# A change to a kernel

A Trainium2 kernel in raw Bass. Each change is traced through the code before it is run; then its result is given, and at the end why.

## The inputs

From the reference program:

~~~python
kernel_name = 'mk_lm_tower_d2_tok_ids512_r4_522131'
~~~

The reference program's inputs, by name, type and shape:

~~~text
x: int32 [64, 256]
L0_tok_weight: float32 [8000, 128]
L0_attn_Wqkv: float32 [384, 128]
L0_attn_temperature: float32 [8, 1, 1]
L0_attn_Wproj: float32 [128, 128]
L0_attn_bproj: float32 [128]
L0_ffn_W_router: float32 [128, 32]
L0_ffn_b_router: float32 [32]
L0_ffn_W_up: float32 [8, 128, 341]
L0_ffn_b_up: float32 [8, 341]
L0_ffn_W_down: float32 [32, 341, 128]
L0_ffn_b_down: float32 [32, 128]
L1_attn_Wq: float32 [128, 1024]
L1_attn_Wk: float32 [128, 1024]
L1_attn_Wv: float32 [128, 1024]
L1_attn_Wo: float32 [1024, 128]
L1_attn_bo: float32 [128]
L1_ffn_gate_w: float32 [128, 8]
L1_ffn_gate_b: float32 [8]
L1_ffn_w1: float32 [8, 128, 256]
L1_ffn_b1: float32 [8, 256]
L1_ffn_w2: float32 [8, 256, 128]
L1_ffn_b2: float32 [8, 128]
~~~

## The kernel

This version passes the check below. Parts that the changes do not touch are left out, as marked.

~~~python
from contextlib import ExitStack
import concourse.bass as bass
from concourse import mybir
F32 = mybir.dt.float32
F16 = mybir.dt.float16
F32R = mybir.dt.float32r
BF16 = mybir.dt.bfloat16
U32 = mybir.dt.uint32
U16 = mybir.dt.uint16
I32 = mybir.dt.int32
ALU = mybir.AluOpType
ACT = mybir.ActivationFunctionType
AX = mybir.AxisListType
P = 128
C = 128
NTOK = 64 * 256
NT = NTOK // P
TG = 4
# ... lines 19 to 25 left out
ROW = C + E0
# ... lines 27 to 30 left out
PORTS = ((0, 14), (14, 22), (22, 27), (27, 30), (30, 32))
NKA = 3
NK = len(PORTS)
XR, WR, YR = 11, 8, 4
REGS = [(g1 - g0) * TG * P + UT for g0, g1 in PORTS]
AREAS = [E1 * (r + UT) for r in REGS]
BASES = [sum(AREAS[:k]) for k in range(NK)]
NUNS = [2 * TG * (g1 - g0) + E1 for g0, g1 in PORTS]
# ... lines 39 to 45 left out
def portion(g):
    return [k for k, (g0, g1) in enumerate(PORTS) if g0 <= g < g1][0]
def place_steps():
    steps, at, ends, slot = [], {}, [], 0
    for k, (g0, g1) in enumerate(PORTS):
# ... lines 51 to 61 left out
    def __init__(self, eng, sem, base=0):
        self.eng, self.sem, self.base, self.n = eng, sem, base, 0
# ... lines 64 to 68 left out
def lm_tower(nc, x, L0_tok_weight, L0_attn_Wqkv, L0_attn_temperature, L0_attn_Wproj, L0_attn_bproj,
# ... lines 70 to 72 left out
    with ExitStack() as ctx:
        def sb(name, shape, dt=F32):
            return ctx.enter_context(nc.sbuf_tensor(name, shape, dt))
        def sem(name):
            return ctx.enter_context(nc.semaphore(name))
        bank = [ctx.enter_context(nc.psum_tensor(f"bank{n}", [P, 512], F32)) for n in range(8)]
        hbuf = nc.dram_tensor("hbuf", (NTOK, C), F32).ap()
        xrow = nc.dram_tensor("xrow", (NTOK, ROW), F32).ap()
# ... lines 81 to 134 left out
        xr = sb("xr", [P, 2, TG, ROW])
# ... lines 136 to 139 left out
        bproj3 = sb("bproj3", [P, TG * C], BF16)
        brout3 = sb("brout3", [P, TG * E0], BF16)
        pa = sb("pa", [P, NT, E0])
        kb = sb("kb", [P, NG * P])
        lanes = sb("lanes", [P, P])
        before = sb("before", [P, P])
        slot16 = sb("slot16", [P, CAP], F16)
        slotc = sb("slotc", [P, TG])
        junk = sb("junk", [P, NG * P], BF16)
        half16 = vo_place[:, 0:2].rearrange("p k n -> p (k n)").bitcast(U16)
        thr = sb("thr", [P, 1])
        thrh = sb("thrh", [P, 1])
        thrw = sb("thrw", [P, 2], U32)
        cand = sb("cand", [P, 2])
        keep = sb("keep", [P, 1])
        need = sb("need", [P, 1])
        cnt = sb("cnt", [P, 1])
        cnta = sb("cnta", [P, 1])
        lanesh = mtemp
        lanes16 = sb("lanes16", [P, P], BF16)
        candc = sb("candc", [P, 1])
        quota = sb("quota", [P, 1])
        diag = sb("diag", [E0, 2, E0])
        tq = sb("tq", [P, 2, E0])
        pc = sb("pc", [P, E0, P])
        xg_more = pc[:, 0:4 * TG].rearrange("p (q j) c -> p q j c", q=4)
        def xg_at(g):
            return xg[:, g % 8] if g % 8 < 4 else xg_more[:, g % 8 - 4]
        def probs_of(p):
            return xr[:, p, :, C:ROW]
        sel = sb("sel", [P, 2, P])
        cum = sb("cum", [P, 2, P])
        base = sb("base", [P, 2])
        edge = sb("edge", [P, 2])
        tab = sb("tab", [P, P + 1], F16)
        from0 = sb("from0", [P, CAP], F16)
        oneh = sb("oneh", [P, CAP], F16)
# ... lines 177 to 183 stand in the diff
        bupT = sb("bupT", [P, 3, 8])
        bupg = sb("bupg", [P, 3])
        wdn = sb("wdn", [P, 2, 3, C])
        ac = sb("ac", [P, 3, TG * P])
        gate = sb("gate", [P, 2, TG])
        ye = sb("ye", [P, 2, TG, C])
        identb = sb("identb", [P, P], BF16)
        causal = sb("causal", [P, 3 * P])
        wT = sb("wT", [P, 3, C])
        wqk = sb("wqk", [P, H1, C])
        wvo = sb("wvo", [P, H1, C])
        bo = sb("bo", [P, C])
        hx = sb("hx", [P, 2, 2, C])
        hb = sb("hb", [P, 2, 2, C])
        h3 = sb("h3", [P, 2, 2, C])
        st3 = sb("st3", [P, 2, 6])
        mv3 = sb("mv3", [P, 2, 2])
        r3 = sb("r3", [P, 3, 2])
        xn3 = sb("xn3", [P, 2, C])
        xT3 = sb("xT3", [P, 2, 2 * P])
        gT = sb("gT", [P, 2, 4 * P])
        vo = vo_place[:].rearrange("p (q j) n -> p q j n", q=2)
        nmax = sb("nmax", [P, 4, 2])
        rsum = sb("rsum", [P, 4, 2])
        rinv = sb("rinv", [P, 4, 2])
        pr_flat = pr_place[:].rearrange("p k n -> p (k n)")
        pr = pr_flat[:, 0:15 * P].rearrange("p (k n) -> p k n", k=5)
        prT = pr_flat[:, 15 * P:21 * P].rearrange("p (k n) -> p k n", k=2)
        w1s = pa[:, 0:64].rearrange("p j e -> p (j e)").rearrange("p (x f) -> p x f", x=E1)
        w2s = pa[:, 64:128].rearrange("p j e -> p (j e)").rearrange("p (x k m) -> p x (k m)", x=E1, k=2)
        gw = sb("gw", [P, E1])
        gb = sb("gb", [P, E1])
        b1n = sb("b1n", [E1, F1])
        b1T = sb("b1T", [P, E1, 2])
        which = sb("which", [P, E1])
        beforeb = sb("beforeb", [P, P], BF16)
        onesb = sb("onesb", [P, P], BF16)
# ... lines 221 to 241 left out
        padrow = sb("padrow", [P, XW])
        ends = sb("ends", [1, NK, E1], U32)
        ui = sb("ui", [P, NK], I32)
        uf = sb("uf", [P, NK])
        row0f = sb("row0f", [P, NK, E1])
        nun = sb("nun", [P, E1])
        nuni = sb("nuni", [P, E1], U32)
        cun = sb("cun", [P, E1])
        past = sb("past", [P, E1])
        ux = sb("ux", [P, 1])
        ur = sb("ur", [P, 1])
        unit_x = sb("unit_x", [P, NK], U32)
        unit_r = sb("unit_r", [P, NK], U32)
        pcf = pc[:].rearrange("p e t -> p (e t)")
        b2s = pcf[:, 3072:4096].rearrange("p (x c) -> p x c", x=E1)
        xu = kb[:, 2592:2592 + XR * XW].rearrange("p (u c) -> p u c", u=XR)
        wu = pa[:].rearrange("p j e -> p (j e)")[:, 0:6 * WB].rearrange("p (u c) -> p u c", u=6)
        wu_more = sb("wu_more", [P, 2, WB])
        xTu = pcf[:, 0:256].rearrange("p (u t) -> p u t", u=2)
        hTu = pcf[:, 256:1024].rearrange("p (u k t) -> p u k t", u=3, k=2)
        yw = pcf[:, 1024:1280].rearrange("p (u c) -> p u c", u=2)
        yu = pcf[:, 1280:1792].rearrange("p (u c) -> p u c", u=YR)
        vof = vo_place[:].rearrange("p k n -> p (k n)")
        xu_end = pr_place[:].rearrange("p k n -> p (k n)")[:, 0:ER * XW].rearrange("p (u c) -> p u c", u=ER)
        wu_end = vof[:, 0:4 * WB].rearrange("p (u c) -> p u c", u=4)
        def xu_at(t):
            return xu[:, t % XR] if t < RING else xu_end[:, (t - RING) % ER]
        def wu_at(t):
            q = t % WR if t < RING else (t - RING) % ER
            return wu[:, q] if q < 6 else wu_more[:, q - 6] if q < WR else wu_end[:, q - WR]
        zx = junk[:].bitcast(F32).rearrange("p (q j c) -> p q j c", q=2, j=TG)
        h3x = pcf[:, 2048:3072].rearrange("p (q j c) -> p q j c", q=2, j=TG)
        res = pcf[:, 3072:4096].rearrange("p (q j c) -> p q j c", q=2, j=TG)
        with ExitStack() as early:
            def sbe(name, shape):
                return early.enter_context(nc.sbuf_tensor(name, shape, F32))
            wqn = sbe("wqn", [P, H1 * C])
# ... lines 279 to 287 stand in the diff
        prep_c = sem("prep_c")
        ids_ready = sem("ids_ready")
        idst_ready = sem("idst_ready")
        gathered = [[sem(f"gathered{w}{p}") for p in range(2)] for w in range(2)]
        root_ready = sem("root_ready")
        bias_step = sem("bias_step")
        xn_ready = sem("xn_ready")
        xT_mm = sem("xT_mm")
        xT_ready = sem("xT_ready")
        kv_mm = sem("kv_mm")
        kv_ready = sem("kv_ready")
        q_mm = sem("q_mm")
        q_ready = sem("q_ready")
        kvs_mm = sem("kvs_mm")
        md_ready = sem("md_ready")
        o_mm = sem("o_mm")
        o_ready = sem("o_ready")
        oT_mm = sem("oT_mm")
        oT_ready = sem("oT_ready")
        y_mm = sem("y_mm")
        h1_ready = sem("h1_ready")
        x2_ready = sem("x2_ready")
        x2T_mm = sem("x2T_mm")
        x2T_ready = sem("x2T_ready")
        lg_mm = sem("lg_mm")
        lg_sub = sem("lg_sub")
        lg_exp = sem("lg_exp")
        p_ready = sem("p_ready")
        pa_ready = sem("pa_ready")
        pT_mm = sem("pT_mm")
        pT_ready = sem("pT_ready")
        stored = [sem(f"stored{p}") for p in range(2)]
        stored_x = [sem(f"stored_x{p}") for p in range(2)]
        dve_step = sem("dve_step")
        lanes_s = sem("lanes_s")
        pcT_mm = sem("pcT_mm")
        pc_ready = sem("pc_ready")
# ... lines 325 to 327 left out
        cnt_act_ready = sem("cnt_act_ready")
        cand_ready = sem("cand_ready")
        cnt_mm = sem("cnt_mm")
        find_step = sem("find_step")
        diag_ready = sem("diag_ready")
        tq_mm = sem("tq_mm")
        tq_ready = sem("tq_ready")
        cum_ready = sem("cum_ready")
        base_mm = sem("base_mm")
        sel_step = sem("sel_step")
        oneh_ready = sem("oneh_ready")
        tab_mm = sem("tab_mm")
        idx_ready = sem("idx_ready")
        xe_in = [sem(f"xe_in{p}") for p in range(2)]
        xeT_mm = sem("xeT_mm")
        xeT_ready = sem("xeT_ready")
        wup_in = [sem(f"wup_in{p}") for p in range(2)]
        wdn_in = [sem(f"wdn_in{p}") for p in range(2)]
        up_mm = sem("up_mm")
        ac_ready = sem("ac_ready")
        dn_mm = sem("dn_mm")
        ye_ready = sem("ye_ready")
        added = [sem(f"added{p}") for p in range(2)]
        w_c = sem("w_c")
        masks_begun = sem("masks_begun")
        mask_set = sem("mask_set")
        wT_mm = sem("wT_mm")
        wT_ready = sem("wT_ready")
        fold_mm = sem("fold_mm")
        fold_ready = sem("fold_ready")
        h2_in = [sem(f"h2_in{p}") for p in range(2)]
        hb_ready = sem("hb_ready")
        prep_step = sem("prep_step")
        xn3_ready = sem("xn3_ready")
        xT3_mm = sem("xT3_mm")
        xT3_ready = sem("xT3_ready")
        part_ready = sem("part_ready")
# ... lines 365 to 370 stand in the diff
        max_ready = sem("max_ready")
        exp_ready = sem("exp_ready")
        rinv_ready = sem("rinv_ready")
        pr_ready = sem("pr_ready")
        prT_mm = sem("prT_mm")
        prT_ready = sem("prT_ready")
        head_mm = sem("head_mm")
        h3_ready = sem("h3_ready")
        h3_out = [sem(f"h3_out{p}") for p in range(2)]
        NB = NTOK // (2 * P)
        GBANK, VBANK, SBANK, TBANK, OBANK = 0, 2, (3, 4), 5, 1
        S_LAG, N_LAG, T_LAG, O_LAG = 1, 2, 4, 5
# ... lines 383 to 388 stand in the diff
        xn4_ready = sem("xn4_ready")
        xT4_mm = sem("xT4_mm")
        xT4_ready = sem("xT4_ready")
        gate_mm = sem("gate_mm")
        lg4_ready = sem("lg4_ready")
        gap_ready = sem("gap_ready")
        gap_exp = sem("gap_exp")
        mask_ready = sem("mask_ready")
        rank_mm = sem("rank_mm")
        rank_read = sem("rank_read")
        twice = sem("twice")
        pos_ready = sem("pos_ready")
        spread = sem("spread")
        padded = sem("padded")
        table_step = sem("table_step")
        table_ready = sem("table_ready")
        xu_in = [sem(f"xu_in{q}") for q in range(WR)]
        end_in = xu_in + [sem(f"end_in{q}") for q in range(WR, ER)]
        def end_there(j):
            q = j % ER
            return 32 * (j // ER + 1 + (len(range(q, RING, WR)) if q < WR else 0))
        xy_mm = sem("xy_mm")
        xTu_ready = sem("xTu_ready")
        bundled = sem("bundled")
        yw_ready = sem("yw_ready")
        upu_mm = sem("upu_mm")
        hTu_ready = sem("hTu_ready")
        yu_ready = sem("yu_ready")
        z_out = [sem(f"z_out{q}") for q in range(YR)]
        z_in = [sem(f"z_in{p}") for p in range(2)]
        res_step = sem("res_step")
        res_ready = sem("res_ready")
        out_done = [sem(f"out_done{p}") for p in range(2)]
        BIAS_STEPS = 20
        NU = E0 // 4
        NP = NG // 2
        def portion_of(t):
            return [k for k in range(NK) if UNIT0[k] <= t < UNIT0[k + 1]][0]
# ... lines 427 to 429 left out
        U = NB * H1
# ... lines 431 to 434 left out
        for t, u in SLOT_OF.items():
            early = u - 4 if t < RING + WR else max(u - 4 - min(3, (t - RING - WR + 2) // 2), (PORTS[portion_of(t)][1] + 1) * 2 * H1 + H1 + 1)
# ... lines 437 to 457 left out
        for k, (g0, g1) in enumerate(PORTS[:-1]):
# ... lines 459 to 461 left out
        assert list(RESULT_AT.values()) == list(range(PORTS[-1][0]))
# ... lines 463 to 474 left out
        def _(sp):
# ... lines 476 to 549 left out
            def pad_regions(k):
                g1 = PORTS[k][1]
# ... lines 552 to 584 left out
            def turn_result(c):
# ... lines 586 to 588 left out
                if c < NG:
                    k = portion(c)
                    if c == PORTS[k][0]:
                        for q in range(YR):
                            sp.wait_ge(z_out[q], given(UNIT0[k + 1], q))
                        for q in range(2):
                            sp.wait_ge(h3_out[q], 16 * PORTS[k][1])
# ... lines 596 to 603 left out
            for u in range(NI * 2 * H1):
# ... lines 605 to 608 left out
                if h == 1 and n + 2 < NB:
# ... lines 610 to 612 left out
                if h == O_LAG and 1 <= n <= NB:
# ... lines 614 to 616 left out
                for k in range(NK):
                    if (i, p, h) == (PORTS[k][1] + 1, 1, 4 if k < NK - 1 else 0):
# ... lines 619 to 623 left out
            for c in range(PORTS[NK - 1][0], NG + 2):
# ... lines 625 to 628 left out
        def _(pool):
# ... lines 630 to 712 left out
            def take(e, q):
# ... lines 714 to 716 left out
                for c in range(TG):
                    pool.indirect_dma_start(out=xe[:, p, c], out_offset=None, in_=xrow,
# ... lines 719 to 780 left out
            for u in range(NI * 2 * H1):
                n, h = u // H1, u % H1
                i, p = n // 2, n % 2
                if h == 0 and n < NB:
# ... lines 785 to 800 left out
        def _(act):
            act.wait_ge(consts, 7)
            act.wait_ge(prep_t, 5)
            act.activation(ids[:], bank[0][:, 0:P], ACT.Copy).then_inc(ids_ready, 1)
            act.activation(wqkvT[:], bank[1][:, 0:3 * C], ACT.Copy).then_inc(prep_c, 1)
            act.activation(wprojT[:], bank[2][:, 0:C], ACT.Copy).then_inc(prep_c, 1)
            act.wait_ge(prep_t, 7)
            act.activation(headc[:], bank[3][:, 0:H0], ACT.Copy).then_inc(prep_c, 1)
            act.activation(mtemp[:], bank[4][:, 0:P], ACT.Copy).then_inc(prep_c, 1)
# ... lines 810 to 821 left out
            def second_turned(g, p):
                act.wait_ge(x2T_mm, g + 1)
                act.activation(x2T[:, p], bank[4 * p + 3][:, :], ACT.Copy).then_inc(x2T_ready, 1)
# ... lines 825 to 827 left out
            def probs_turned(g, p):
                act.wait_ge(pT_mm, g + 1)
                act.activation(kb[:, bass.ds(g * P, P)], bank[4 * p + 3][:, 0:P], ACT.Copy).then_inc(pT_ready, 1)
            def one(v, w):
                i = 2 * v + w
                g0, r0 = 2 * i, 2 * (i - 1)
                for p in range(2):
                    act.wait_ge(xT_mm, g0 + p + 1)
                    act.activation(xT[:, p], bank[4 * p][:, :], ACT.Copy).then_inc(xT_ready, 1)
                for p in range(2):
                    for m in range(2):
# ... lines 839 to 841 left out
                        act.activation(vv[:, p, 2 * m:2 * m + 2, 0:C], b2[:, :, C:2 * C], ACT.Copy).then_inc(kv_ready, 1)
# ... lines 843 to 857 left out
                for p in range(2):
                    act.wait_ge(oT_mm, g0 + p + 1)
                    act.activation(oT[:, p], bank[4 * p + 1][:, :], ACT.Copy).then_inc(oT_ready, 1)
# ... lines 861 to 875 left out
            for k in range(0, 8, 2):
                act.wait_ge(pcT_mm, k + 1)
                act.activation(pc[:, 4 * k:4 * k + 4], bank[k][:, :].rearrange("p (e t) -> p e t", e=4), ACT.Copy).then_inc(pc_ready, 1)
            act.wait_ge(bup_mm, 1)
            act.activation(bupT[:, 0:2], bank[1][:, 0:16].rearrange("p (k u) -> p k u", k=2), ACT.Copy).then_inc(bup_ready, 1)
            act.activation(bupT[0:FCH[2], 2], bank[1][0:FCH[2], 16:24], ACT.Copy).then_inc(bup_ready, 1)
            words = kb[:].bitcast(U16)
            act.wait_ge(pT_ready, NG)
            act.activation(half16[:, HALF:2 * HALF], words[:, 2 * HALF + 1::2], ACT.Copy).then_inc(cnt_act_ready, 1)
            act.wait_ge(cnt_act_ready, 1)
            for b in range(COUNTS - 1):
# ... lines 887 to 890 left out
                if h < H1 and part == 1:
                    act.wait_ge(wT_mm, h + 1)
                    act.activation(wT[:], bank[2][:, 0:3 * C].rearrange("p (k c) -> p k c", k=3), ACT.Copy).then_inc(wT_ready, 1)
                if 1 <= h <= H1 and part == 0:
                    act.wait_ge(fold_mm, h)
                    act.activation(wqk[:, h - 1], bank[3][:, 0:C], ACT.Copy, scale=float(C) ** -0.5).then_inc(fold_ready, 1)
                    act.activation(wvo[:, h - 1], bank[3][:, C:2 * C], ACT.Copy).then_inc(fold_ready, 1)
                if b == 3 * H1 + 1:
                    act.wait_ge(bup_mm, 2)
                    act.activation(b1T[:].rearrange("p x k -> p k x"), bank[2][:, 0:2 * E1].rearrange("p (k x) -> p k x", k=2), ACT.Copy).then_inc(b1_ready, 1)
            act.wait_ge(bup_ready, 2)
            act.wait_ge(consts, 17)
            def rows_turned(e):
                act.wait_ge(xeT_mm, e + 1)
                act.activation(xeT[:], bank[0][:, :], ACT.Copy).then_inc(xeT_ready, 1)
            def hidden(v, last):
                if not first(v):
                    act.wait_ge(ac_ready, 12 * v)
                act.activation(bupg[:, 0:2], bupT[:, 0:2, bass.ds(v, 1)].rearrange("p k a -> p (k a)"), ACT.Copy).then_inc(bup_ready, 1)
                act.activation(bupg[0:FCH[2], 2:3], bupT[0:FCH[2], 2, bass.ds(v, 1)], ACT.Copy).then_inc(bup_ready, 1)
# ... lines 911 to 924 left out
            def turned(n, p):
                act.wait_ge(xT3_mm, n + 1)
                act.activation(xT3[:, p], bank[VBANK][:, 0:2 * P], ACT.Copy)
                act.activation(x_part[0][:, p], bank[VBANK][:, 0:2 * P], ACT.Copy).then_inc(xT3_ready, 1)
            def exps(u, h):
# ... lines 930 to 932 left out
                s2 = bank[SBANK[h % 2]]
                act.activation(pr[:, u % PRN, 0:P], s2[:, 0:P], ACT.Exp, bias=nmax[:, h % 4, 0:1],
                               accum_out=rsum[:, h % 4, 0:1])
                act.activation(pr[:, u % PRN, P:3 * P], s2[:, P:3 * P], ACT.Exp, bias=nmax[:, h % 4, 1:2],
                               accum_out=rsum[:, h % 4, 1:2]).then_inc(exp_ready, 1)
                if u + 2 < NB * H1:
                    set_mask(u + 2)
            def set_mask(u):
                if u >= 2:
                    act.wait_ge(exp_ready, u - 1)
                act.activation(bank[SBANK[u % 2]][:, 0:3 * P], causal[:], ACT.Copy).then_inc(mask_set, 1)
            act.wait_ge(fold_ready, 2 * H1)
            act.activation(wqk_part[0][:], wqk[:], ACT.Copy).then_inc(part_ready, 1)
            act.activation(wvo_part[0][:], wvo[:], ACT.Copy).then_inc(part_ready, 1)
# ... lines 947 to 950 left out
            def gates_turned(g):
                act.wait_ge(xT4_mm, g + 1)
                act.activation(xT4, bank[GBANK][:, :], ACT.Copy).then_inc(xT4_ready, 1)
# ... lines 954 to 956 left out
            def unit_step(c):
                x, up, down = STEPS[c]
                act.wait_ge(xy_mm, c + 1)
                if x is not None:
                    act.activation(xTu[:, x % 2], xy_bank(c)[:, 0:P], ACT.Copy).then_inc(xTu_ready, 1)
                if down is not None:
                    if down >= 2:
                        act.wait_ge(yu_ready, down - 1)
                    act.activation(yw[:, down % 2], xy_bank(c)[:, P:2 * P], ACT.Copy, scale=xu_at(down)[:, C:C + 1])\
                        .then_inc(yw_ready, 1)
                if up is not None:
                    act.wait_ge(upu_mm, up + 1)
                    for k in range(2):
                        ins = act.activation(hTu[:, up % 3, k], up_bank(c)[:, k * P:(k + 1) * P], ACT.Relu,
                                             bias=wu_at(up)[:, F1 + 2 * C + k:F1 + 2 * C + k + 1])
                    ins.then_inc(hTu_ready, 1)
            def load_weights(t):
                q = t - RING
                k = portion_of(t)
                j = t - UNIT0[k]
                act.wait_ge(yu_ready, t - (WR if q < WR else ER) + 1)
                e = act.value_load(unit_x[j:j + 1, k:k + 1], min_val=0, max_val=E1 - 1)
                act.dma_start(wu_at(t), bundle[bass.ds(e, 1)].rearrange("a p c -> (a p) c")).then_inc(end_in[q % ER], 16)
            def heads(i):
                for p in range(2):
                    n = 2 * i + p
                    for h in range(H1):
                        u = H1 * n + h
                        if u - 1 in STEP_AT:
                            unit_step(STEP_AT[u - 1])
                        for t in LOADS.get(u, ()):
                            if t >= RING and (t - RING) % 2:
                                if t - RING < WR:
                                    act.wait_ge(head_mm, U)
                                act.wait_ge(table_ready, portion_of(t) + 1)
                                load_weights(t)
                        if (p, h) == (1, 1) and gated(i - 1):
# ... lines 994 to 1000 stand in the diff
                                .then_inc(vo_ready, 1)
                        if h == 5 and n + 1 < NB:
                            turned(n + 1, 1 - p)
                        if there(u - S_LAG):
                            exps(u - S_LAG, (h - S_LAG) % H1)
                        if (p, h) == (1, 5) and gated(i - 1):
                            gaps(i - 1)
            for i in range(NI):
                heads(i)
        @block.vector
        def _(dve):
            dve.wait_ge(w_in, 16 * 7)
            dve.tensor_copy(idrowf[:], idrow[:]).then_inc(prep_c, 1)
            dve.wait_ge(consts, 7)
            dve.tensor_scalar(headt[:], head[:], temp[:, 0:1], None, ALU.mult).then_inc(prep_c, 1)
            def stats(src, a, steps):
                for j in range(TG):
                    steps.done(dve.bn_stats(st[:, a, j], src[:, j]))
                steps.wait()
                dve.nop(nofuse=True)
                for j in range(TG):
                    ins = dve.bn_aggr(mv[:, a, j], st[:, a, j])
                steps.done(ins)
            def three_parts(row, out, width):
                low = lg[:, 0].rearrange("p j e -> p (j e)")[:, 0:width]
                part = lg[:, 1].rearrange("p j e -> p (j e)")[:, 0:width]
                cut = junk[:, 0:width]
                src = row[:]
                for k in range(3):
                    bias.done(dve.tensor_copy(cut, src))
                    bias.wait()
                    if k == 0:
                        bias.done(dve.tensor_scalar(part, cut, ident[:, 0:1], None, ALU.mult))
                    else:
                        bias.done(dve.scalar_tensor_tensor(out=part, in0=cut, scalar=ident[:, k:k + 1], in1=part, op0=ALU.mult, op1=ALU.add))
                    bias.done(dve.tensor_tensor(low, src, cut, ALU.subtract))
                    bias.wait()
# ... lines 1038 to 1077 left out
            def router_max(g, p, steps):
# ... lines 1079 to 1082 left out
                dve.tensor_tensor(lg[:, p], sums, mx[:, p].unsqueeze(2).to_broadcast([P, TG, E0]), ALU.subtract)\
# ... lines 1084 to 1185 left out
            def settle(b, bit, k0):
                for k, (c0, c1) in enumerate(PIECES):
                    dve.tensor_scalar(junk[:, c0:c1], half16[:, c0:c1], keep[:, 0:1], cand[:, k0 % 2:k0 % 2 + 1], ALU.subtract, ALU.is_ge)\
# ... lines 1189 to 1275 left out
            def gates(e, p, n, guard):
# ... lines 1277 to 1279 left out
                n.done(dve.tensor_copy(gate[:, p], xe[:, p, :, bass.ds(C + e, 1)].rearrange("p c a -> p (c a)")))
# ... lines 1281 to 1329 left out
            def prep_norm(n, p):
# ... lines 1331 to 1333 left out
                for j in range(2):
                    ins = dve.tensor_scalar(xn3[:, j], hx[:, p, j], mv3[:, j, 0:1], r3[:, 0, j:j + 1], ALU.subtract, ALU.mult)
                ins.then_inc(xn3_ready, 1)
            def maxima(u, h):
                dve.wait_ge(s_mm, u + 1)
                s2 = bank[SBANK[h % 2]]
                dve.tensor_reduce(nmax[:, h % 4, 0:1], s2[:, 0:P], AX.X, ALU.max, negate=True)
                dve.tensor_reduce(nmax[:, h % 4, 1:2], s2[:, P:3 * P], AX.X, ALU.max, negate=True).then_inc(max_ready, 1)
# ... lines 1342 to 1373 left out
            def gate_norm(g):
# ... lines 1375 to 1378 left out
                for j in range(TG):
                    ins = dve.tensor_scalar(xr4s[g % 2][:, 0, j, 0:C], hh[:, j], mv4[:, j, 0:1], r4[:, 0, j:j + 1], ALU.subtract, ALU.mult)
                ins.then_inc(xn4_ready, 1)
            def gate_logits(g):
                dve.wait_ge(gate_mm, g + 1)
                dve.tensor_tensor(lg4[:], bank[GBANK][:, 0:TG * E1].rearrange("p (j x) -> p j x", j=TG),
                                  gb[:].unsqueeze(1).to_broadcast([P, TG, E1]), ALU.add).then_inc(lg4_ready, 1)
            def gate_top(g):
# ... lines 1387 to 1397 left out
                dve.tensor_tensor(gap[:], top[:, :, 1], top[:, :, 0], ALU.subtract).then_inc(gap_ready, 1)
# ... lines 1399 to 1440 left out
            for k, (w, part) in enumerate(((wqk, wqk_part), (wvo, wvo_part))):
                dve.wait_ge(part_ready, k + 1)
                dve.tensor_tensor(part[1][:], w[:], part[0][:].bitcast(F32), ALU.subtract).then_inc(parts_split, 1)
            def split(n, p):
                dve.wait_ge(xT3_ready, n + 1)
                dve.tensor_tensor(x_part[1][:, p], xT3[:, p], x_part[0][:, p].bitcast(F32), ALU.subtract).then_inc(parts_split, 1)
# ... lines 1447 to 1459 left out
            def table(k, r):
# ... lines 1461 to 1463 left out
                if r == 0:
                    n_.done(dve.tensor_copy(ends[0:1, k], nextrow[0:1, k]))
                    n_.done(dve.tensor_tensor(nun[:], nextrow[:, k], row0f[:, k], ALU.subtract))
# ... lines 1467 to 1497 left out
                p = c % 2
                dve.wait_ge(res_ready, c)
                dve.wait_ge(z_in[p], 32 * (c // 2 + 1))
                if c >= 2:
                    dve.wait_ge(out_done[p], 16 * (c // 2))
                dve.tensor_tensor(res[:, p], zx[:, p, :, 0:C], zx[:, p, :, C:2 * C], ALU.add).then_inc(res_step, 1)
                dve.wait_ge(res_step, c + 1)
                dve.tensor_tensor(res[:, p], res[:, p], h3x[:, p], ALU.add).then_inc(res_ready, 1)
            def slots(i):
                for p in range(2):
                    n = 2 * i + p
                    for h in range(H1):
                        u = H1 * n + h
                        if h in (1, 2, 3) and n + 1 < NB:
                            root = [prep_root, 5 * (h - 1), 1, 1]
                        elif p == 0 and h in (6, 7) and gated(i - 1):
                            root = [gate_root, 7 * (h - 6), 1, 2]
                        else:
                            root = [None, 0, 0, 0]
                        def root_step(root=root):
                            for _ in range(root[2]):
                                root[0](root[1])
                                root[1] += 1
                            root[2], root[3] = root[3], root[2]
                        if (p, h) == (1, 7) and gated(i - 1):
                            gate_place(i - 1)
                        if (p, h) == (1, 3) and gated(i - 1):
                            gate_logits(i - 1)
                        root_step()
                        if there(u - N_LAG):
                            inverses(u - N_LAG, (h - N_LAG) % H1)
                        if there(u - S_LAG):
                            maxima(u - S_LAG, (h - S_LAG) % H1)
                        root_step()
                        if there(u - N_LAG):
                            norm_first(u - N_LAG, (h - N_LAG) % H1)
                        root_step()
# ... lines 1535 to 1540 stand in the diff
                        if h == 0 and n + 1 < NB:
                            prep_stats(n + 1, 1 - p, i + p)
                        if h == 3 and n + 1 < NB:
                            prep_norm(n + 1, 1 - p)
                        if h == 6 and n + 1 < NB:
                            split(n + 1, 1 - p)
                        if h == O_LAG - 1 and there(u - O_LAG):
                            finish(n - 1, 1 - p, i, p)
                        if (p, h) in GATE_SLOTS and gated(i - 1):
                            GATE_SLOTS[p, h](i - 1)
                        if u - 1 in STEP_AT:
                            unit_out(STEP_AT[u - 1])
                        for k in range(NK):
                            if i == PORTS[k][1] + 1 and p == 0 and h < TABLE_PARTS:
                                table(k, h)
                        if u - LATE in RESULT_AT and u - LATE >= U:
                            results(RESULT_AT[u - LATE])
            split(0, 0)
            GATE_SLOTS = {(0, 5): gate_stats, (0, 7): gate_norm, (1, 4): gate_top,
                          (1, 5): gate_mask, (1, 6): gate_weights}
            for i in range(NI):
                slots(i)
            for c in range(PORTS[NK - 1][0], NG):
                results(c)
        @block.tensor
        def _(pe):
            pe.wait_ge(consts, 7)
            pe.wait_ge(w_in, 16 * 7)
            pe.wait_ge(prep_c, 2)
            pe.transpose(bank[0][:, 0:P], idrowf[:], ident[:]).then_inc(prep_t, 1)
            for k in range(3):
                pe.transpose(bank[1][:, k * P:(k + 1) * P], wqkv_n[:, k], ident[:]).then_inc(prep_t, 1)
            pe.transpose(bank[2][:, 0:P], wproj_n[:], ident[:]).then_inc(prep_t, 1)
            pe.transpose(bank[3][:, 0:H0], head[:], ident[0:H0, 0:H0]).then_inc(prep_t, 1)
            pe.matmul(bank[4][:, 0:P], headt[:], head[:], start=True, stop=True).then_inc(prep_t, 1)
            pe.wait_ge(prep_c, 6)
            pe.wait_ge(bias_step, BIAS_STEPS)
# ... lines 1578 to 1585 left out
            def logits(g, p):
                pe.wait_ge(x2T_ready, g + 1)
                pe.matmul(bank[4 * p + 3][:, 0:TG * E0], onesb[:], brout3[:], start=True, stop=False, skip_group_check=True)
                for j in range(TG):
                    ins = pe.matmul(bank[4 * p + 3][:, j * E0:(j + 1) * E0], x2T[:, p, j * P:(j + 1) * P], wrout[:],
                                    start=False, stop=True, skip_group_check=True)
# ... lines 1592 to 1595 left out
            def one(v, w):
# ... lines 1597 to 1637 left out
                for p in range(2):
# ... lines 1639 to 1642 left out
                    pe.matmul(bank[4 * p + 2][:, :], onesb[:], bproj3[:], start=True, stop=False, skip_group_check=True)
# ... lines 1644 to 1646 left out
                for p in range(2):
                    pe.wait_ge(oT_ready, g0 + p + 1)
                    for j in range(TG):
                        ins = pe.matmul(bank[4 * p + 2][:, j * P:(j + 1) * P], oT[:, p, j * P:(j + 1) * P], wprojT[:],
                                        start=False, stop=True, skip_group_check=True)
# ... lines 1652 to 1674 left out
            def count(b):
                pieces = LAST_PIECES if b == COUNTS - 1 else PIECES
                for k, (c0, c1) in enumerate(pieces):
                    pe.wait_ge(cnt_ready, len(PIECES) * b + k + 1)
                    for c in range(c0, c1, P):
                        ins = pe.matmul(bank[0][:, 0:P], lanes16[:], junk[:, c:c + P], start=(c == 0), stop=(c + P == pieces[-1][1]),
                                        skip_group_check=True)
                if b < COUNTS - 1:
                    pe.wait_ge(cnt_act_ready, b + 2)
                    ins = pe.matmul(bank[0][:, 0:1], lanesh[:], cnta[:, 0:1], start=False, stop=True, skip_group_check=True)
# ... lines 1685 to 1688 left out
            for b in range(COUNTS):
# ... lines 1690 to 1695 left out
                if h < H1 and part == 0:
                    if h > 0:
                        pe.wait_ge(wT_ready, h)
                    for k, w in enumerate((wqn, wkn, wvn)):
# ... lines 1700 to 1730 left out
            def turn_rows(e, p, guard):
                pe.wait_ge(xe_in[p], guard)
                for c in range(TG):
                    ins = pe.transpose(bank[0][:, c * P:(c + 1) * P], xe[:, p, c, 0:C], ident[:])
# ... lines 1735 to 1739 left out
                    if not (last and q >= 2):
                        rows(e + 2)
                    pe.wait_ge(xeT_ready, e + 1)
                    pe.wait_ge(wup_in[p], 16 * (2 * v + q // 2 + 1))
                    for k in range(3):
                        pe.matmul(bank[1 + k][0:FCH[k], :], wup[:, p, k * P:k * P + FCH[k]], xeT[:], start=True, stop=True)\
                            .then_inc(up_mm, 1)
                    if not (last and q >= 1):
                        bases(e + 3)
                    if not (last and q == 3):
                        turn_rows(e + 1, 1 - p, 64 * (2 * v + (q + 1) // 2 + 1))
                    pe.wait_ge(ac_ready, 3 * e + 3)
                    pe.wait_ge(wdn_in[p], 48 * (2 * v + q // 2 + 1))
                    if not (first(v) and q == 0):
                        pe.wait_ge(ye_ready, e)
                    for c in range(TG):
                        for k in range(3):
                            m = FCH[k] + (k == 2)
                            ins = pe.matmul(bank[4][:, c * P:(c + 1) * P], ac[0:m, k, c * P:(c + 1) * P], wdn[0:m, p, k],
                                            start=(k == 0), stop=(k == 2))
                    ins.then_inc(dn_mm, 1)
            serve(0, False)
            for v in range(1, NU - 1):
                serve(v, False)
            serve(NU - 1, True)
            pe.wait_ge(fold_ready, 2 * H1)
            pe.wait_ge(ye_ready, E0)
            pe.wait_ge(idx_ready, E0)
            pe.wait_ge(consts4, 14 + 3 * NK)
            PARTS = ((1, 0), (0, 1), (0, 0))
            def turned(n):
                pe.wait_ge(xn3_ready, n + 1)
                if not first(n):
                    pe.wait_ge(vo_ready, 4 * n)
                for j in range(2):
                    ins = pe.transpose(bank[VBANK][:, j * P:(j + 1) * P], xn3[:, j], ident[:])
                ins.then_inc(xT3_mm, 1)
# ... lines 1777 to 1785 stand in the diff
                pe.wait_ge(pr_ready, u + 1)
                if u >= 1:
                    pe.wait_ge(prT_ready, u)
                for k in range(3):
                    ins = pe.transpose(bank[TBANK][:, k * P:(k + 1) * P], pr[:, u % PRN, k * P:(k + 1) * P], ident[:])
                ins.then_inc(prT_mm, 1)
            def sums(u, h, p, n):
                o = bank[OBANK]
                pe.wait_ge(prT_ready, u + 1)
                if h == 0:
                    pe.wait_ge(vo_ready, 4 * n + 4)
                    if n >= 1:
                        pe.wait_ge(h3_ready, n)
                v0, v1 = (vo[:, p, j, h * C:(h + 1) * C] for j in range(2))
                pe.matmul(o[:, 0:P], prT[:, h % 2, 0:P], v0, start=(h == 0), stop=False, skip_group_check=True)
                pe.matmul(o[:, P:2 * P], prT[:, h % 2, P:2 * P], v0, start=False, stop=False, skip_group_check=True)
                pe.matmul(o[:, P:2 * P], prT[:, h % 2, 2 * P:3 * P], v1, start=False, stop=(h == H1 - 1),
                          skip_group_check=True).then_inc(head_mm, 1)
            def unit_step(c):
                x, up, down = STEPS[c]
                if upto(free_at(c), 0):
                    pe.wait_ge(xTu_ready, upto(free_at(c), 0))
                if upto(free_at(c), 2):
                    pe.wait_ge(yw_ready, upto(free_at(c), 2))
                if x is not None:
                    if x < RING:
                        pe.wait_ge(xu_in[x % WR], 32 * (x // WR + 1))
                    else:
                        pe.wait_ge(end_in[(x - RING) % ER], end_there(x - RING))
                    ins = pe.transpose(xy_bank(c)[:, 0:P], xu_at(x)[:, 0:C], ident[:])
                if down is not None:
                    pe.wait_ge(hTu_ready, down + 1)
                    for k in range(2):
                        ins = pe.matmul(xy_bank(c)[:, P:2 * P], hTu[:, down % 3, k], wu_at(down)[:, F1 + k * C:F1 + (k + 1) * C],
                                        start=(k == 0), stop=(k == 1))
                ins.then_inc(xy_mm, 1)
                if up is not None:
                    pe.wait_ge(xTu_ready, up + 1)
                    if upto(free_at(c), 1):
                        pe.wait_ge(hTu_ready, upto(free_at(c), 1))
                    for k in range(2):
                        ins = pe.matmul(up_bank(c)[:, k * P:(k + 1) * P], wu_at(up)[:, k * P:(k + 1) * P], xTu[:, up % 2],
                                        start=True, stop=True)
                    ins.then_inc(upu_mm, 1)
            def slots(i):
                for p in range(2):
                    n = 2 * i + p
                    for h in range(H1):
                        u = H1 * n + h
                        if h == 0 and n < NB:
# ... lines 1836 to 1844 stand in the diff
                                pe.wait_ge(xT4_ready, i)
                            if (p, h) == (1, 4) and gated(i - 1):
                                pe.wait_ge(lg4_ready, i)
                            for k in range(2):
                                for m, (a, b) in enumerate(PARTS):
                                    ins = pe.matmul(bank[GBANK][:, k * 2 * P:(k + 1) * 2 * P], wqk_part[a][:, h + k], x_part[b][:, p],
                                                    start=(m == 0), stop=(m == 2))
                            ins.then_inc(g_mm, 1)
                        if h == 5 and n + 1 < NB:
                            turned(n + 1)
                        if there(u - S_LAG):
                            scores(u - S_LAG, (h - S_LAG) % H1, p if h >= S_LAG else 1 - p, n if h >= S_LAG else n - 1)
                        if h < 4 and n < NB:
                            if h == 0 and p == 0 and gated(i - 2):
                                pe.wait_ge(rank_read, i - 1)
                            if h > 0:
                                pe.wait_ge(vo_ready, 4 * n + h)
                            for m, (a, b) in enumerate(PARTS):
                                ins = pe.matmul(bank[VBANK][:, :], x_part[b][:, p, (h % 2) * P:(h % 2 + 1) * P],
                                                wvo_part[a][:, 4 * (h // 2):4 * (h // 2) + 4], start=(m == 0), stop=(m == 2))
                            ins.then_inc(vo_mm, 1)
                        if there(u - T_LAG):
                            turns(u - T_LAG, (h - T_LAG) % H1)
                        if there(u - O_LAG):
                            sums(u - O_LAG, (h - O_LAG) % H1, p if h >= O_LAG else 1 - p, n if h >= O_LAG else n - 1)
                        if (p, h) == (1, 6) and gated(i - 1):
                            if n + 1 < NB:
                                pe.wait_ge(xT3_ready, n + 2)
                            if n >= NB:
                                pe.wait_ge(vo_ready, 4 * NB)
                                pe.wait_ge(rank_read, i - 1)
                            gate_ranks(i - 1)
                        if u == U + H1:
                            pe.wait_ge(prT_ready, U)
                            pe.wait_ge(h3_ready, NB)
                        if u in STEP_AT:
                            unit_step(STEP_AT[u])
            def gate_turn(g):
                pe.wait_ge(xn4_ready, g + 1)
                for j in range(TG):
                    ins = pe.transpose(bank[GBANK][:, j * P:(j + 1) * P], xr4s[g % 2][:, 0, j, 0:C], ident[:])
                ins.then_inc(xT4_mm, 1)
            def gate_products(g):
                pe.wait_ge(xT4_ready, g + 1)
                for j in range(TG):
                    ins = pe.matmul(bank[GBANK][:, j * E1:(j + 1) * E1], xT4[:, j * P:(j + 1) * P], gw[:], start=True, stop=True)
# ... lines 1891 to 1924 left out
~~~

## The check

Each version is built for the chip and then run in the instruction-level simulator with its race detector on. The run must end, and the outputs must be finite and agree with the reference within bounds. A version can fail by a data race, a semaphore race, a deadlock, NaN or inf, wrong values, a read of memory that it has not written, or a refusal by the build. The simulator fills memory that was never written with NaN and refuses most reads of bytes that still belong to an earlier tile. The race detector takes semaphore waits and drains, with what follows from them, as order. Queue order serves between TensorE's matmuls and transposes, except in the row-tile case below; on another engine it does not order a compute instruction's write after an earlier compute instruction's read, whatever the distance. It also counts as data races, when nothing orders them, two engines on one PSUM bank and 32-partition quadrant, reads included; two matmuls from different row tiles of one tiling mode into one bank and quadrant; and two Pool instructions in which different Q7 cores both read or both write the same 16 partitions, the cores being counted from each operand's start partition. A wait on an engine's compute instruction covers its earlier compute instructions. Most reads of SBUF or PSUM bytes last written under another tensor's name are refused, padding included.

## Change 1, to the kernel above

~~~diff
--- before.py
+++ after.py
@@ -177,7 +177,6 @@
         tbase = sb("tbase", [P, TG])
         cnt4 = sb("cnt4", [P, TG])
         idx = sb("idx", [P, 4, TG], U32)
-        xe = sb("xe", [P, 2, TG, ROW])
         xeT = sb("xeT", [P, TG * P])
         wup = sb("wup", [P, 2, FF])
         bup_n = sb("bup_n", [8, FF])
@@ -279,9 +278,11 @@
             wkn = sbe("wkn", [P, H1 * C])
             wvn = sbe("wvn", [P, H1 * C])
             won = sbe("won", [P, H1, C])
+            xe = sbe("xe", [P, 2, TG, ROW])
         wqk_part = [sb(f"wqk_part{k}", [P, H1, C], F32R) for k in range(2)]
         wvo_part = [sb(f"wvo_part{k}", [P, H1, C], F32R) for k in range(2)]
         x_part = [sb(f"x_part{k}", [P, 2, 2 * P], F32R) for k in range(2)]
+        g_part = sb("g_part", [P, 2, 2, 2, P], F32R)
         w_in = sem("w_in")
         consts = sem("consts")
         prep_t = sem("prep_t")
@@ -365,6 +366,8 @@
         parts_split = sem("parts_split")
         g_mm = sem("g_mm")
         g_ready = sem("g_ready")
+        g_low = sem("g_low")
+        g_early = sem("g_early")
         vo_mm = sem("vo_mm")
         vo_ready = sem("vo_ready")
         s_mm = sem("s_mm")
@@ -383,6 +386,10 @@
         PRN = 5
         def there(u, count=NB * H1):
             return not isinstance(u, int) or 0 <= u < count
+        SPLIT_FROM = PORTS[0][1] * 2 + 4
+        def late_half(h):
+            v = bank[GBANK][:, :].rearrange("p (k q) -> p k q", k=2)[:, :, P:2 * P]
+            return v, g_part[:, h // 2 % 2]
         consts4 = sem("consts4")
         b1_ready = sem("b1_ready")
         d_step = sem("d_step")
@@ -994,7 +1001,13 @@
                             gates_turned(i - 1)
                         if h % 2 == 0 and n < NB:
                             act.wait_ge(g_mm, 4 * n + h // 2 + 1)
-                            act.activation(gT[:, h // 2 % 2], bank[GBANK][:, :], ACT.Copy).then_inc(g_ready, 1)
+                            if n < SPLIT_FROM:
+                                act.activation(gT[:, h // 2 % 2], bank[GBANK][:, :], ACT.Copy).then_inc(g_ready, 1)
+                            else:
+                                late, parts = late_half(h)
+                                act.activation(parts[:, 0], late, ACT.Copy).then_inc(g_ready, 1)
+                                act.activation(gT[:, h // 2 % 2].rearrange("p (k q) -> p k q", k=2)[:, :, 0:P],
+                                               bank[GBANK][:, :].rearrange("p (k q) -> p k q", k=2)[:, :, 0:P], ACT.Copy).then_inc(g_early, 1)
                         if h < 4 and n < NB:
                             act.wait_ge(vo_mm, 4 * n + h + 1)
                             act.activation(vo[:, p, h % 2, (h // 2) * 512:(h // 2 + 1) * 512], bank[VBANK][:, :], ACT.Copy)\
@@ -1535,6 +1548,10 @@
                         if there(u - N_LAG):
                             norm_rest(u - N_LAG, (h - N_LAG) % H1)
                         root_step()
+                        if h % 2 == 0 and SPLIT_FROM <= n < NB:
+                            late, parts = late_half(h)
+                            dve.wait_ge(g_ready, 4 * n + h // 2 + 1)
+                            dve.tensor_tensor(parts[:, 1], late, parts[:, 0].bitcast(F32), ALU.subtract).then_inc(g_low, 1)
                         if there(u - T_LAG):
                             turn(u - T_LAG, (h - T_LAG) % H1)
                         root_step()
@@ -1777,9 +1794,19 @@
             def scores(u, h, p, n):
                 s2 = bank[SBANK[h % 2]]
                 g = gT[:, h // 2 % 2, (h % 2) * 2 * P:(h % 2 + 1) * 2 * P]
-                pe.wait_ge(g_ready, 4 * n + h // 2 + 1)
+                if n < SPLIT_FROM:
+                    pe.wait_ge(g_ready, 4 * n + h // 2 + 1)
+                else:
+                    pe.wait_ge(g_early, 4 * (n - SPLIT_FROM) + h // 2 + 1)
                 pe.wait_ge(mask_set, u + 1)
                 pe.matmul(s2[:, 0:P], g[:, 0:P], xT3[:, p, 0:P], start=False, stop=True, skip_group_check=True)
+                if n >= SPLIT_FROM:
+                    pe.wait_ge(g_low, 4 * (n - SPLIT_FROM) + h // 2 + 1)
+                    for m, (a, b) in enumerate(PARTS):
+                        ins = pe.matmul(s2[:, P:3 * P], g_part[:, h // 2 % 2, b, h % 2], x_part[a][:, p], start=False, stop=(m == 2),
+                                        skip_group_check=True)
+                    ins.then_inc(s_mm, 1)
+                    return
                 pe.matmul(s2[:, P:3 * P], g[:, P:2 * P], xT3[:, p], start=False, stop=True, skip_group_check=True)\
                     .then_inc(s_mm, 1)
             def turns(u, h):
@@ -1836,9 +1863,15 @@
                             pe.wait_ge(parts_split, n + 3)
                         if (p, h) == (1, 1) and gated(i - 1):
                             pe.wait_ge(g_ready, min(4 * n + 1, 4 * NB))
+                            if n >= SPLIT_FROM:
+                                pe.wait_ge(g_early, min(4 * (n - SPLIT_FROM) + 1, 4 * (NB - SPLIT_FROM)))
+                                pe.wait_ge(g_low, min(4 * (n - SPLIT_FROM) + 1, 4 * (NB - SPLIT_FROM)))
                             gate_turn(i - 1)
                         if (p, h) == (1, 3) and gated(i - 1):
                             pe.wait_ge(g_ready, min(4 * n + 2, 4 * NB))
+                            if n >= SPLIT_FROM:
+                                pe.wait_ge(g_early, min(4 * (n - SPLIT_FROM) + 2, 4 * (NB - SPLIT_FROM)))
+                                pe.wait_ge(g_low, min(4 * (n - SPLIT_FROM) + 2, 4 * (NB - SPLIT_FROM)))
                             gate_products(i - 1)
                         if h % 2 == 0 and n < NB:
                             if (p, h) == (1, 2) and gated(i - 1):
~~~

### Trace

1. The hunks, in order.
 - `xe` (`[P, 2, TG, ROW]`) leaves the permanent tensors and becomes the last tensor of the `early` stack, after `wqn, wkn, wvn, won`.
 - `g_part` (`[P, 2, 2, 2, P]`, F32R) is allocated after `x_part`.
 - Semaphores `g_low` and `g_early` are new.
 - `SPLIT_FROM = PORTS[0][1] * 2 + 4` = 32, and `late_half(h)` gives the late columns of `bank[GBANK]` (bank 0) and `g_part[:, h // 2 % 2]`.
 - ScalarE, n >= 32: one copy of bank 0 becomes two, the late halves into `parts[:, 0]` (`g_ready`), the early halves into `gT` (`g_early`).
 - VectorE, even h, n >= 32: waits for `g_ready`, subtracts `parts[:, 0]` from bank 0's late half into `parts[:, 1]` (`g_low`).
 - TensorE `scores`: waits for `g_early`, then `g_low`; three F32R products replace one fp32 product on `s2[:, P:3 * P]`.
 - TensorE `slots`: two extra waits before `gate_turn` and `gate_products`.

2. Placement of `xe`. The printed slices give C = 128, H1 = 8 and E0 = 32, so ROW = 160. The four weights take 4 x 4096 = 16384 bytes per partition, and `xe` takes 2*4*160*4 = 5120, at 16384..21504 if the stack is allocated in order. Afterwards `wqk_part` and `wvo_part` take 16384, `x_part` 16384..20480 and `g_part` 20480..24576. Before, the same region plus the separate `xe` came to 20480 + 5120 = 25600, so the peak falls by 1024 bytes. Space is no concern.

3. Can `x_part` or `g_part` be written while `xe` is still read? `x_part[0]` is written in ScalarE `turned` after `act.wait_ge(xT3_mm, n + 1)`. TensorE issues the transposes behind that increment after `pe.wait_ge(ye_ready, E0)` and after every `turn_rows`, so its reads of `xe` are covered. The VectorE read in `gates` feeds `gate`, which scales `ye`; the producer lines are left out, but `ye_ready` at 32 stands for all scaled experts. `g_part` is written much later. Reads are also preceded by writes under the new names: `x_part[0]` by ScalarE, `x_part[1]` by `split`, `g_part[..., 0]` and `[..., 1]` by the new instructions. This closes on the printed lines.

4. Counts. `g_ready` still rises once per pair, four per window, so `4 * n + h // 2 + 1` stays right: n = 32, h = 0 gives 129; n = 40, h = 4 gives 163; n = 63, h = 6 gives 256 = 4 * NB. `g_early` and `g_low` start at n = 32: 1 for the first pair, 35 for n = 40, h = 4, and 128 at the end, equal to the `min` cap 4 * (64 - 32). No deadlock shows: at slot h ScalarE and VectorE need only that slot's products, and TensorE needs `g_low` at slot h + 1.

5. Indexing. Bank 0 holds two heads of 256 columns; `late` takes columns 128..255 of each, so `parts` is `[P, 2, 2, P]` with (high/low, head). `scores` reads `g_part[:, h // 2 % 2, b, h % 2]` as stationary and `x_part[a][:, p]`, 256 columns, as moving. The three PARTS products are low*high, high*low and high*high, which replaces the fp32 product up to the low*low term. Output is 256 columns of one bank, with `start=False` over the mask as before. Values look right.

6. Reuse of `g_part`. Slot h of a pair writes index `h // 2 % 2`, last read by head h - 3 at TensorE slot h - 2. ScalarE waits for `g_mm` of slot h, issued later on TensorE, which covers those reads. VectorE waits for `g_ready`, which follows that wait. The `x_part` reads of head 7 at the next window's slot 0 precede the `turned` transposes at slot 5, so the overwrite is ordered as for `xT3`.

7. Now bank 0 itself between ScalarE and VectorE. On ScalarE the two instructions are `act.activation(parts[:, 0], late, ACT.Copy).then_inc(g_ready, 1)` and then a copy of `[:, :, 0:P]` of `bank[GBANK]` with `.then_inc(g_early, 1)`. VectorE does `dve.wait_ge(g_ready, 4 * n + h // 2 + 1)` and then a `tensor_tensor` reading `late` from the same bank.
 At n = 32, h = 0 (u = 256), `g_ready` reaches 129 when the first copy completes. The second copy, which reads bank 0 over all 128 partitions, and the VectorE subtraction of bank 0 over all 128 partitions can then run together. They read different columns, but the Trainium skill's PSUM page states that two engines on one bank and quadrant at the same time raise a collision, reads against reads and disjoint columns included.

8. Does some other wait order that pair? VectorE would need `g_early` or something after it. In slot u it passes `maxima(u - 1)`, which waits for `s_mm` at u; that score is for head u - 1, and needs `g_early` only of the previous pair. The steps two heads back depend on `exps(u - 2)`, issued on ScalarE in slot u - 1, before this slot's copies. The bodies of `inverses`, `norm_first`, `norm_rest` and the root steps are left out, but they belong to head u - 2 or to normalisation, and `g_early` is waited on only by TensorE in the diff. The first thing that depends on this `g_early` is `scores(u)` at slot u + 1, and it also waits for `g_low`.
 In the other direction, the second copy waits for nothing from VectorE after the first copy. The pair is unordered, in every even slot from n = 32.

9. TensorE against bank 0: the next products into it come at slot h + 2, after `scores` waited for both `g_early` and `g_low`; `gate_turn` at (1, 1) and `gate_products` at (1, 3) have their own waits. Those close. The subtraction has one PSUM tensor input, and its output is in SBUF; the operands are legal.

10. Weighing: allocation, counts, indexing and TensorE ordering hold. The one fault is the unordered pair of bank 0 reads by ScalarE and VectorE, starting at window 32 and present on every schedule as a missing order. The forecast is a PSUM bank conflict reported as a data race.

Verdict before the run: it fails with a data race (chance of passing: 5 in 100).

### Result

The version failed with a data race.

~~~text
PsumBankConflict: PSUM bank conflict (core 0): DVE READ(bank0) and the earlier Activation READ(bank0) both use PSUM bank 0, partitions 0-31, and nothing orders them: the earlier instruction is Activation instruction #1911 and engine DVE is only synchronized with Activation instructions through #1910.
Prior Instruction I-18446 : ACT Activation out=[dt.float32@gT_set:[[1024, 128], [256, 2], [1, 128]]] in=[dt.float32@bank0_set:[[512, 128], [256, 2], [1, 128]], 0, 1, 0] func=ActivationFunctionType.Copy  update:S[g_early]++1
Current Instruction I-32316 : DVE TensorTensor wait:S[g_ready]>=129 out=[dt.float32r@g_part_set+256:[[1024, 128], [1, 256]]] in=[dt.float32@bank0_set+128:[[512, 128], [256, 2], [1, 128]], dt.float32@g_part_set:[[1024, 128], [1, 256]]] op=AluOpType.subtract  update:S[g_low]++1
~~~

## Trying a fix

Step 7 found this: Activation #1911 is the early-half copy raising `g_early`; DVE is synchronized only through #1910, the late-half copy that makes `g_ready` 129. VectorE must wait for the matching `g_early` count, which covers both copies and leaves TensorE's waits unchanged.

~~~diff
--- before.py
+++ after.py
@@ -1551,5 +1551,5 @@
                         if h % 2 == 0 and SPLIT_FROM <= n < NB:
                             late, parts = late_half(h)
-                            dve.wait_ge(g_ready, 4 * n + h // 2 + 1)
+                            dve.wait_ge(g_early, 4 * (n - SPLIT_FROM) + h // 2 + 1)
                             dve.tensor_tensor(parts[:, 1], late, parts[:, 0].bitcast(F32), ALU.subtract).then_inc(g_low, 1)
                         if there(u - T_LAG):
~~~

The new count runs from 1 at window 32 to 128 at window 63, matching one `g_early` increment per pair. It also covers the earlier ScalarE write of `parts[:, 0]`. The second copy waits for nothing from VectorE, so no cycle appears, and TensorE still waits for `g_low` before reusing bank 0. No space changes. The remaining risk is a second fault hidden in left-out lines, such as the lifetime of `xe` or a late value error. Chance of passing: 88 in 100.

The patched version passed the check.

The run confirms that waiting on `g_early` orders the pair, and the simulator shows no second fault; the patched version was not run on a chip. It cures the fault. It gives up the overlap of subtraction and early-half copy, which was the fault itself, and keeps the split and the first product of `scores`, which does not wait for its `g_low`. "VectorE must wait for the matching `g_early` count" is too strong: `g_ready` raised by the second copy would also order the pair.

## Why change 1 failed

The deciding rule stands on the Trainium skill's PSUM page and in the check: no two engines on one bank and 32-partition quadrant at once, two reads included. Before the change one copy evacuated bank 0, and the subtraction did not exist.

A chip would be harmed where the two overlap: the page measured ScalarE read against VectorE read raising `PSUM_COLLISION`, with mostly wrong data. This kernel on a chip: not run.

The trace in hindsight. Steps 7 and 8 decided it, naming both instructions and the missing order; the message confirms each.

Step 8 has one slip: "The first thing that depends on this `g_early` is `scores(u)` at slot u + 1". At (1, 1) and (1, 3), where `gated(i - 1)` holds, the `g_early` waits before `gate_turn` and `gate_products` come first in that slot. They are TensorE waits, each with the matching `g_low` wait right behind it, so whatever TensorE raises after them comes behind the subtraction and the missing order stands.

The numbers of steps 2 and 4 recount correctly. Step 3 rested partly on left-out `ye` lines, step 8 on unseen bodies such as `inverses`; the message settles the latter for this pair. The patched version's pass supports, in the simulator, the moved `xe` and the counts of `g_ready`, `g_early` and `g_low`.

To carry over. When one PSUM evacuation is split into two reads and another engine joins on the same bank and 32-partition quadrant, check that each of the reads is ordered against that engine's access, for example by its wait on a semaphore that the last of the reads raises, since disjoint columns and read-only access do not prevent a bank conflict.
